# A change to a kernel

A Trainium2 kernel in raw Bass. Each change is traced through the code before it is run; then its result is given, and at the end why.

## The kernel

This version passes the check below. Parts that the changes do not touch are left out, as marked.

~~~python
from contextlib import ExitStack
import numpy as np
import concourse.bass as bass
from concourse import mybir
P = 128
ALU = mybir.AluOpType
ACT = mybir.ActivationFunctionType
F32 = mybir.dt.float32
F32R = mybir.dt.float32r
BF16 = mybir.dt.bfloat16
I32 = mybir.dt.int32
L = 3
EPS = 1e-5
FAR = 65536.0
APART = 1048576.0
EDGES = P - 1
def reach(eng, sem, count):
    if count > 0:
        eng.wait_ge(sem, count)
def build_program(nc, x, wT, bl, g, b, a_prelu, ident_in, const_in, edge_cols_in, edge_last_in, edge_rows_in,
                  edge_no_in, out):
    N, D = x.shape
    KC = D // P
    ET = edge_cols_in.shape[2]
    EP = ET * P
    NT = -(-(N + ET) // P)
    assert D == 512 and ET % 2 == 0 and NT > ET and N < 2 ** 15
    edge_units = [(t, t + 1) for t in range(0, ET, 2)]
    plain_units = [tuple(range(t, min(t + 2, NT))) for t in range(ET, NT, 2)]
    UL = len(edge_units) + len(plain_units)
    UNITS = L * UL
    def order(lead):
        left, gaps = len(plain_units) - lead - 1, len(edge_units) - 1
        first = [lead + left * i // gaps for i in range(gaps + 1)]
        units = plain_units[:lead]
        for i in range(gaps):
            units += [edge_units[i], *plain_units[first[i]:first[i + 1]]]
        return units + edge_units[-1:] + plain_units[-1:]
    LEAD = len(plain_units) - 2 * len(edge_units) + 1
    assert LEAD >= 20
    ORDERS = [order(LEAD)] * (L - 1) + [order(8)]
    AHEAD = [[sum(len(t) for t in units[:i]) for i in range(UL)] for units in ORDERS]
    MADE_AT = [{tiles[0]: l * UL + pos for pos, tiles in enumerate(units)} for l, units in enumerate(ORDERS)]
    EDGE_AT = [MADE_AT[l][tiles[0]] for l in range(L) for tiles in edge_units]
    class Unit:
        def __init__(self, no):
            self.no = no
            self.exists = 0 <= no < UNITS
            if not self.exists:
                return
            self.l, self.pos = divmod(no, UL)
            self.tiles = ORDERS[self.l][self.pos]
            self.n = len(self.tiles)
            self.edge = self.tiles[0] < ET
            self.ahead = NT * self.l + AHEAD[self.l][self.pos]
            self.upto = self.ahead + self.n
            self.r2, self.r3 = no % 2, no % 3
            self.eno = len(edge_units) * self.l + self.tiles[0] // 2
            self.ring, self.lap = self.pos % OB, self.pos // OB
            self.o_ahead, self.o_upto = self.ahead - NT * (L - 1), self.upto - NT * (L - 1)
    def uses(ring, n, below):
        return len(range(ring, below, n))
    h_dram = [nc.dram_tensor(f"h{l + 1}_scratch", [NT * P, D], F32).ap() for l in range(L - 1)]
    xp_dram = nc.dram_tensor("x_by_slot", [NT * P, D], F32).ap()
    node_dram = nc.dram_tensor("node_of_rank", [EP, 1], I32).ap()
    slot_dram = nc.dram_tensor("slot_of_node", [NT * P, 1], I32).ap()
    rowtab_dram = nc.dram_tensor("edge_row_table", [ET, 2 * P], F32).ap()
    with ExitStack() as ctx:
        def sb(name, shape, dt=F32, where=ctx):
            return where.enter_context(nc.sbuf_tensor(name, shape, dt))
        def sem(name):
            return ctx.enter_context(nc.semaphore(name))
        OB = 6
        wide = [P, KC, D]
        w_hi, w_lo = [None] * (2 * L), [None] * (2 * L)
        for w in range(2, 2 * L):
            w_hi[w], w_lo[w] = sb(f"w_hi{w}", wide, F32R), sb(f"w_lo{w}", wide, F32R)
        stage = sb("stage", wide)
        w_neg, bias_neg = sb("w_neg", [P, KC]), sb("bias_neg", [P, L])
        ident = sb("ident", [P, P])
        const = sb("const", [P, const_in.shape[1]])
        gain = sb("gain", [P, L, D])
        shift = sb("shift", [P, L, D])
        bias_rows = sb("bias_rows", [P, L, D])
        nought = sb("nought", [P, D], F32R)
        ones_full = sb("ones_full", [P, P], F32R)
        slope = sb("slope", [P, 1])
        sign = sb("sign", [P, 1])
        minus_half = sb("minus_half", [P, 4])
        eps = sb("eps", [P, 1])
        hin = [sb(f"hin{i}", [P, 2, D]) for i in range(3)]
        hT_hi = [sb(f"hT_hi{i}", [P, 2, KC, P], F32R) for i in range(2)]
        hT_lo = [sb(f"hT_lo{i}", [P, 2, KC, P], F32R) for i in range(2)]
        y = [sb(f"y{i}", [P, 2, D]) for i in range(2)]
        hout = [sb(f"hout{i}", [P, 2, D]) for i in range(3)]
        junk = [sb(f"junk{i}", [P, D]) for i in range(2)]
        ssq = [sb(f"ssq{i}", [P, 4]) for i in range(2)]
        veps = [sb(f"veps{i}", [P, 4]) for i in range(2)]
        rstd = [sb(f"rstd{i}", [P, 4]) for i in range(2)]
        osum = [sb(f"osum{i}", [P, 2]) for i in range(OB)]
        oneg = [sb(f"oneg{i}", [P, 2]) for i in range(OB)]
        omove = [sb(f"omove{i}", [P, 2]) for i in range(OB)]
        msg = [sb(f"msg{i}", [P, D]) for i in range(2)]
        rowtab = sb("rowtab", [P, 2, 2, P])
        same = [sb(f"same{i}", [P, P]) for i in range(2)]
        over = [sb(f"over{i}", [P, P]) for i in range(2)]
        sumT = [sb(f"sumT{i}", [P, KC, P]) for i in range(2)]
        sT_hi = [sb(f"sT_hi{i}", [P, KC, P], F32R) for i in range(2)]
        sT_lo = [sb(f"sT_lo{i}", [P, KC, P], F32R) for i in range(2)]
        edge_cols = sb("edge_cols", [P, 3, ET], I32)
        node_get = sb("node_get", [P, NT], I32)
        node_put = sb("node_put", [P, NT], I32)
        src_slot = sb("src_slot", [P, ET], I32)
        slot_int = sb("slot_int", [P, NT], I32)
        rank_row = sb("rank_row", [P, ET], I32)
        node_found = sb("node_found", [P, ET], I32)
        dcol = sb("dcol", [P, ET])
        ncol = sb("ncol", [P, ET])
        dlast = sb("dlast", [P, ET])
        is_end = sb("is_end", [P, ET])
        apart = sb("apart", [P, ET])
        offs = sb("offs", [P, ET])
        rank = sb("rank", [P, ET])
        total = sb("total", [P, 1])
        fcol = sb("fcol", [P, ET])
        key = sb("key", [P, ET])
        key_int = sb("key_int", [P, ET], I32)
        key_part = sb("key_part", [P, ET], I32)
        key_hi, key_lo = sb("key_hi", [P, ET]), sb("key_lo", [P, ET])
        zeros = sb("zeros", [P, ET])
        SHARE = 12
        shared_hi, shared_lo = sb("shared_hi", [P, SHARE]), sb("shared_lo", [P, SHARE])
        HB = 3
        room = sumT[0][:].rearrange("p k n -> p (k n)").bitcast(BF16)
        HW = NT + 1 + P
        tiles_above = [room[:, HW * i:HW * i + NT + 1] for i in range(HB)]
        places_from = [room[:, HW * i + NT + 1:HW * (i + 1)] for i in range(HB)]
        room = hout[0][:].rearrange("p j d -> p (j d)").bitcast(BF16)
        signs_above = [room[:, HW * i:HW * i + NT + 1] for i in range(HB)]
        signs_from = [room[:, HW * i + NT + 1:HW * (i + 1)] for i in range(HB)]
        short = sumT[1][:, 2:4, :].rearrange("p k n -> p (k n)").bitcast(BF16)
        tile_row, place_row = short[:, 0:NT + 1], short[:, NT + 1:HW]
        ones_short, twos_short = sb("ones_short", [P, P], BF16), sb("twos_short", [P, P], BF16)
        table = sb("table", [P, NT])
        table_int = sumT[1][:, 0, :].bitcast(I32)
        edge_rows = msg[0][0:ET, 0:3 * P].bitcast(I32).rearrange("t (c p) -> t c p", c=3)
        rowf = msg[1][0:ET, 0:3 * P].rearrange("t (c p) -> t c p", c=3)
        rows_out = rowtab[0:ET, 0, :, :]
        edge_no, first, run = over[1][0:ET, :], over[0][0:ET, :], same[0][0:ET, :]
        runs_ahead = sb("runs_ahead", [1, ET + 1])
        ahead_col = sb("ahead_col", [ET, 1])
        TRI, TILE_ROW, PLACE_ROW = 0, P, P + NT + 1
        EDGE_NO, SLOT_NO, DEAD = 2 * P + NT + 1, 2 * P + NT + 1 + ET, 2 * P + 2 * NT + 1 + ET
        tri = const[:, TRI:TRI + P]
        edge_no_col = const[:, EDGE_NO:EDGE_NO + ET]
        slot_no = const[:, SLOT_NO:SLOT_NO + NT]
        dead_far = const[:, DEAD:DEAD + ET]
        sb("up_to_128", [P, 32])
        early = ExitStack()
        for w in range(2):
            w_hi[w], w_lo[w] = sb(f"w_hi{w}", wide, F32R, early), sb(f"w_lo{w}", wide, F32R, early)
        early.close()
        o_sb = [sb(f"o_sb{i}", [P, 2, D]) for i in range(OB)]
        ps_t = ctx.enter_context(nc.psum_tensor("ps_t", [P, 2, D], F32))
        ps_z = [ctx.enter_context(nc.psum_tensor(f"ps_z{i}", [P, 2, D], F32)) for i in range(2)]
        ps_s = [ctx.enter_context(nc.psum_tensor(f"ps_s{i}", [P, D], F32)) for i in range(2)]
        count_a, count_b = ps_s[0][:, 0:NT], ps_s[1][:, 0:NT]
        ends_ahead, ends_in_all = ps_s[0][:, 2 * P:2 * P + ET], ps_s[1][:, 2 * P:2 * P + ET]
        last_runs, ahead_turned = ps_s[1][0:1, 3 * P:3 * P + ET], ps_s[1][0:ET, 3 * P + ET:3 * P + ET + 1]
        W_SLOT = {1: 3, 2: 24, 3: 32, 4: 40, 5: 48}
        W_DIAG = (2, 4)
        BATCH = 8
        BATCHES = -(-ET // BATCH)
        KNOWN_SLOT = [EDGE_AT[BATCH // 2 * b] - 4 for b in range(BATCHES)]
        EARLY, HALF = 18, 11
        NODE_SLOT = [2 + t if t < EARLY else EDGE_AT[(t - EARLY) // 2] + 1 + t % 2 for t in range(ET)]
        ROW_SLOT, SRC_AHEAD = 1, 5
        PLACES = [T + i for T in EDGE_AT[:len(edge_units)] for i in (0, 1, 2, 2)]
        REST = range(UL, EDGE_AT[len(edge_units)] - SRC_AHEAD - 1)
        LATER = NT - ET - len(PLACES)
        PLACES += [REST[i * len(REST) // LATER] for i in range(LATER)]
        EDGE_PLACES = (EDGE_AT[1:HALF] + [T + i for T in EDGE_AT[HALF:len(edge_units)] for i in range(3)]
                       + [UL - 1, UL - 1, UL - 1])
        PUT_SLOT = EDGE_PLACES[:ET] + PLACES
        assert all(NODE_SLOT[t] < KNOWN_SLOT[t // BATCH] < PUT_SLOT[t] for t in range(ET))
        assert len(PUT_SLOT) == NT and max(PUT_SLOT) < EDGE_AT[len(edge_units)] - SRC_AHEAD
        LATE = [Unit(no) for no in range(UNITS - 5, UNITS)]
        assert LATE[3].edge and LATE[4].n == 1
        def stats(T):
            last, old = Unit(T - 1), Unit(T - 4)
            if old.exists and (old.l < L - 1 or old.no >= LATE[0].no):
                old = Unit(-1)
            return last, old, slice(0 if last.exists else 2, 4 if old.exists else 2)
        ident_in_sem, const_in_sem = sem("ident_in_sem"), sem("const_in_sem")
        cols_in, rows_in, affine_in, bias_in = sem("cols_in"), sem("rows_in"), sem("affine_in"), sem("bias_in")
        stage_in, w_mean, w_high, w_low, w_diag, w_signed = (
            sem("stage_in"), sem("w_mean"), sem("w_high"), sem("w_low"), sem("w_diag"), sem("w_signed"))
        bias_mean, bias_moved, seeded, filled = sem("bias_mean"), sem("bias_moved"), sem("seeded"), sem("filled")
        ready, prep, small, row_step = sem("ready"), sem("prep"), sem("small"), sem("row_step")
        split_out, counted, count_read = sem("split_out"), sem("counted"), sem("count_read")
        signs_out, signs_counted, first_keys = sem("signs_out"), sem("signs_counted"), sem("first_keys")
        rowtab_stored, node_stored = sem("rowtab_stored"), sem("node_stored")
        nodes_found = [sem(f"nodes_found{b}") for b in range(BATCHES)]
        slots_put, src_found = sem("slots_put"), sem("src_found")
        nodes_known, table_turned, table_done = sem("nodes_known"), sem("table_turned"), sem("table_done")
        x_in = [[sem(f"x_in{i}_{j}") for j in range(2)] for i in range(3)]
        h_in = [sem(f"h_in{i}") for i in range(3)]
        xp_stored = [sem(f"xp_stored{i}") for i in range(3)]
        h_stored = [sem(f"h_stored{i}") for i in range(3)]
        turned, high, low, z_ready = sem("turned"), sem("high"), sem("low"), sem("z_ready")
        squared, veps_done, rstd_done = sem("squared"), sem("veps_done"), sem("rstd_done")
        gained, shifted, h_done, affine_signed = sem("gained"), sem("shifted"), sem("h_done"), sem("affine_signed")
        rt_in = sem("rt_in")
        m_in = [sem(f"m_in{j}") for j in range(2)]
        e_same, e_summed, e_carry, e_high, e_low = (
            sem("e_same"), sem("e_summed"), sem("e_carry"), sem("e_high"), sem("e_low"))
        xr_in = [sem(f"xr_in{i}") for i in range(OB)]
        o_put = [[sem(f"o_put{i}_{j}") for j in range(2)] for i in range(OB)]
        o_summed, o_mean, o_squared = sem("o_summed"), sem("o_mean"), sem("o_squared")
        o_move, o_done = sem("o_move"), sem("o_done")
        late_veps, late_rstd = sem("late_veps"), sem("late_rstd")
        def rows(dram, u):
            return dram[P * u.tiles[0]:P * (u.tiles[0] + u.n), :].rearrange("(j p) d -> p j d", p=P)
        def sync_program(sp):
            def load_weight(w):
                if w == 1:
                    sp.wait_ge(turned, 1)
                if w > 0:
                    sp.wait_ge(w_low, KC * w)
                sp.dma_start(stage[:], wT[w].rearrange("(c p) k -> p c k", p=P)).then_inc(stage_in, 16)
            def spread(vector, count):
                return vector.rearrange("(a d) -> a d", a=1).to_broadcast([count, vector.shape[0]])
            def store_x(u):
                if u.l > 0:
                    return
                for j in range(u.n):
                    sp.wait_ge(x_in[u.r3][j], 16 * (u.no // 3 + 1))
                sp.dma_start(rows(xp_dram, u), hin[u.r3][:, 0:u.n, :]).then_inc(xp_stored[u.r3], 16)
            def load_h(u):
                if u.l == 0:
                    return
                source = MADE_AT[u.l - 1][u.tiles[0]]
                sp.wait_ge(turned, u.no - 2)
                sp.wait_ge(h_stored[source % 3], 16 * (source // 3 + 1))
                if u.no - 3 < UL:
                    sp.wait_ge(xp_stored[u.r3], 16 * uses(u.r3, 3, UL))
                sp.dma_start(hin[u.r3][:, 0:u.n, :], rows(h_dram[u.l - 1], u)).then_inc(h_in[u.r3], 16)
            def load_rowtab(u):
                if not u.edge:
                    return
                if u.eno == 0:
                    sp.wait_ge(rowtab_stored, 16)
                reach(sp, e_same, 2 * u.eno)
                t = u.tiles[0]
                pair = rowtab_dram[t:t + 2, :].rearrange("(a t) c -> a (t c)", a=1)
                sp.dma_start(rowtab[:].rearrange("p j c e -> p (j c e)"),
                             pair.to_broadcast([P, 4 * P])).then_inc(rt_in, 16)
            def store_h(u):
                if u.l == L - 1:
                    return
                sp.wait_ge(h_done, u.no + 1)
                sp.dma_start(rows(h_dram[u.l], u), hout[u.r3][:, 0:u.n, :]).then_inc(h_stored[u.r3], 16)
            def load_residual(u):
                if u.l < L - 1:
                    return
                if u.pos == 0:
                    sp.wait_ge(z_ready, NT)
                    for r in range(3):
                        sp.wait_ge(xp_stored[r], 16 * uses(r, 3, UL))
                for j in range(2):
                    reach(sp, o_put[u.ring][j], 16 * u.lap)
                sp.dma_start(o_sb[u.ring][:, 0:u.n, :], rows(xp_dram, u)).then_inc(xr_in[u.ring], 16)
            sp.dma_start(edge_cols[:], edge_cols_in).then_inc(cols_in, 16)
# ... lines 274 to 287 left out
            for T in range(-5, UNITS + 3):
                for stage_, ahead in ((store_x, 2), (load_h, 3), (load_residual, -1), (load_rowtab, 5), (store_h, -3)):
                    u = Unit(T + ahead)
                    if u.exists:
                        stage_(u)
# ... lines 293 to 298 left out
        def tensor_program(pe):
            def count_tile(i):
                pe.wait_ge(split_out, i + 1)
                above, from_ = tiles_above[i % HB], places_from[i % HB]
                pe.matmul(count_a, twos_short[:], above[:, 0:NT], start=i == 0, stop=False)
                end = i == ET - SHARE - 1
                pe.matmul(count_a, from_, above[:, 1:NT + 1], start=False, stop=end)
                pe.matmul(count_b, from_, above[:, 0:NT], start=i == 0, stop=end).then_inc(counted, 1)
            def count_shared(i):
                pe.wait_ge(signs_out, i + 1)
                above, from_ = signs_above[i % HB], signs_from[i % HB]
                pe.matmul(count_a, ones_short[:], above[:, 0:NT], start=False, stop=False)
                pe.matmul(count_a, ones_short[:], above[:, 1:NT + 1], start=False, stop=False)
                pe.matmul(count_a, from_, above[:, 1:NT + 1], start=False, stop=False)
                pe.matmul(count_b, from_, above[:, 0:NT], start=False, stop=False).then_inc(signs_counted, 1)
            def turn(u):
                if u.l == 0:
                    for j in range(u.n):
                        pe.wait_ge(x_in[u.r3][j], 16 * (u.no // 3 + 1))
                else:
                    pe.wait_ge(h_in[u.r3], 16 * (u.no // 3 + 1 - uses(u.r3, 3, UL)))
                reach(pe, low, u.no)
                for j in range(u.n):
                    for k in range(KC):
                        mm = pe.transpose(ps_t[:, j, k * P:(k + 1) * P], hin[u.r3][:, j, k * P:(k + 1) * P], ident[:])
                mm.then_inc(turned, 1)
            def sum_messages(u, j):
                if not u.edge:
                    return
                if u.eno == 0:
                    pe.wait_ge(table_done, 1)
                    pe.wait_ge(row_step, 6)
                pe.wait_ge(e_same, 2 * u.eno + j + 1)
                pe.wait_ge(m_in[j], 16 * (u.eno + 1))
                reach(pe, e_carry, 2 * u.eno + j - 1)
                for k in range(KC):
                    mm = pe.matmul(ps_s[j][:, k * P:(k + 1) * P], msg[j][:, k * P:(k + 1) * P], same[j][:],
                                   start=True, stop=True)
                mm.then_inc(e_summed, 1)
            def mm3(acc, a_hi, a_lo, w, stop):
                for k in range(KC):
                    for a, ww in ((a_hi, w_hi[w]), (a_hi, w_lo[w]), (a_lo, w_hi[w])):
                        mm = pe.matmul(acc, a[:, k, :], ww[:, k, :], start=False, skip_group_check=True,
                                       stop=stop and k == KC - 1 and a is a_lo)
                return mm
            def product_self(u, j):
                if j >= u.n:
                    return
                if j == 0:
                    pe.wait_ge(low, u.no + 1)
                    if u.pos == 0:
                        pe.wait_ge(w_low, KC * (2 * u.l + 1))
                pe.wait_ge(filled, u.ahead + j + 1)
                mm = mm3(ps_z[u.r2][:, j, :], hT_hi[u.r2][:, j], hT_lo[u.r2][:, j], 2 * u.l, not u.edge)
                if not u.edge:
                    mm.then_inc(z_ready, 1)
            def product_mean(u, j):
                if not u.edge:
                    return
                if u.tiles[0] == 0 and j == 0:
                    pe.wait_ge(w_low, KC * (2 * u.l + 2))
                pe.wait_ge(e_low, 2 * u.eno + j + 1)
                mm3(ps_z[u.r2][:, j, :], sT_hi[j], sT_lo[j], 2 * u.l + 1, True).then_inc(z_ready, 1)
            def turn_table():
                pe.transpose(ps_s[0][0:ET, 0:P], table[:, 0:ET], ident[:]).then_inc(table_turned, 1)
            def idle_work(count):
                for _ in range(count):
                    pe.matmul(ps_z[1][:, 1, :], ones_full[:], nought[:], start=True, stop=True)
# ... lines 367 to 384 left out
            idle_work(24)
            turn(Unit(0))
            idle_work(8)
            for T in range(UNITS):
                ahead, u = Unit(T + 1), Unit(T)
                if T == 0:
                    product_self(u, 0)
# ... lines 392 to 407 left out
        def scalar_program(act):
            def center(w, c):
                act.wait_ge(stage_in, 16 * (w + 1))
                if w > 0:
                    act.wait_ge(squared, Unit(W_SLOT[w] + c).ahead)
                reach(act, w_signed, w - 1)
                reach(act, w_low, KC * (w - 1) + c + 1)
                nc.scalar.activation(junk[0][:], stage[:, c, :], ACT.Identity, scale=-1.0 / D,
                                     accum_out=w_neg[:, c:c + 1]).then_inc(w_mean, 1)
                act.wait_ge(w_mean, KC * w + c + 1)
                nc.scalar.activation(w_hi[w][:, c, :], stage[:, c, :], ACT.Identity,
                                     bias=w_neg[:, c:c + 1]).then_inc(w_high, 1)
            def center_bias(l):
                rows_, mean = bias_rows[:, l, :], bias_neg[:, l:l + 1]
                nc.scalar.activation(junk[0][:], rows_, ACT.Identity, scale=-1.0 / D, accum_out=mean).then_inc(bias_mean, 1)
                act.wait_ge(bias_mean, l + 1)
                nc.scalar.activation(rows_, rows_, ACT.Identity, bias=mean).then_inc(bias_moved, 1)
            def take_high(u):
                act.wait_ge(turned, u.no + 1)
                reach(act, z_ready, Unit(u.no - 2).upto if u.no >= 2 else 0)
                nc.scalar.copy(hT_hi[u.r2][:, 0:u.n].rearrange("p j k n -> p (j k n)"),
                               ps_t[:, 0:u.n, :].rearrange("p j d -> p (j d)")).then_inc(high, 1)
            def square(u, j):
                if j >= u.n:
                    return
                act.wait_ge(z_ready, u.ahead + j + 1)
                reach(act, veps_done, u.no - 1)
                reach(act, squared, Unit(u.no - 1).ahead + j + 1 if u.no > 0 else 0)
                nc.scalar.activation(junk[j][:], ps_z[u.r2][:, j, :], ACT.Square,
                                     accum_out=ssq[u.r2][:, j:j + 1]).then_inc(squared, 1)
            def variance(T):
                last, old, at = stats(T)
                if last.exists:
                    act.wait_ge(squared, last.upto)
                if old.exists:
                    act.wait_ge(o_squared, old.o_upto)
                reach(act, rstd_done, T - 2)
                nc.scalar.activation(veps[(T - 1) % 2][:, at], ssq[(T - 1) % 2][:, at], ACT.Identity, scale=1.0 / D,
                                     bias=eps[:, 0:1]).then_inc(veps_done, 1)
            def late_variance(u):
                act.wait_ge(o_squared, u.o_upto)
                if u.no - 2 >= LATE[0].no:
                    act.wait_ge(late_rstd, u.no - 2 - LATE[0].no + 1)
                else:
                    act.wait_ge(rstd_done, u.no + 2)
                at = slice(2, 4)
                nc.scalar.activation(veps[(u.no + 3) % 2][:, at], ssq[(u.no + 3) % 2][:, at], ACT.Identity, scale=1.0 / D,
                                     bias=eps[:, 0:1]).then_inc(late_veps, 1)
            def fill(u, j):
                if j >= u.n:
                    return
                if u.no >= 2:
                    before = Unit(u.no - 2)
                    act.wait_ge(gained, min(before.ahead + j + 1, before.upto))
                nc.scalar.copy(ps_z[u.r2][:, j, :], bias_rows[:, u.l, :]).then_inc(filled, 1)
            def take_sum_high(u, j):
                if not u.edge:
                    return
                act.wait_ge(e_carry, 2 * u.eno + j + 1)
                if u.eno > 0:
                    before = Unit(EDGE_AT[u.eno - 1])
                    act.wait_ge(z_ready, before.ahead + j + 1)
                nc.scalar.copy(sT_hi[j][:], sumT[j][:]).then_inc(e_high, 1)
            def out_square(u, j):
                if u.l < L - 1 or j >= u.n:
                    return
                act.wait_ge(o_mean, u.pos + 1)
                if u.pos == 0:
                    act.wait_ge(w_low, 2 * L * KC)
                if u.no - 2 >= LATE[0].no:
                    act.wait_ge(late_veps, u.no - 2 - LATE[0].no + 1)
                else:
                    reach(act, veps_done, u.no + 2)
                nc.scalar.activation(stage[:, 2 * u.r2 + j, :], o_sb[u.ring][:, j, :], ACT.Square, bias=oneg[u.ring][:, j:j + 1],
                                     accum_out=ssq[(u.no + 3) % 2][:, 2 + j:3 + j]).then_inc(o_squared, 1)
            def out_norm(u, j):
                if u.l < L - 1 or j >= u.n:
                    return
                act.wait_ge(o_move, u.pos + 1)
                nc.scalar.activation(o_sb[u.ring][:, j, :], o_sb[u.ring][:, j, :], ACT.Identity,
                                     scale=rstd[(u.no + 3) % 2][:, 2 + j:3 + j], bias=omove[u.ring][:, j:j + 1]).then_inc(o_done, 1)
# ... lines 489 to 501 left out
            for T in range(-1, UNITS - 1):
                last, ahead, u = Unit(T - 1), Unit(T + 1), Unit(T)
                if last.exists:
                    square(last, 1)
                if T > 0:
                    variance(T)
                if ahead.exists:
                    take_high(ahead)
                old = Unit(T - 4)
                if old.exists:
                    out_norm(old, 0)
                    out_norm(old, 1)
                if ahead.exists:
                    fill(ahead, 0)
                old = Unit(T - 3)
                if old.exists:
                    out_square(old, 0)
# ... lines 519 to 557 left out
        def gpsimd_program(pool):
            def add_diagonal(w):
                pool.wait_ge(stage_in, 16 * (w + 1))
                pool.wait_ge(ident_in_sem, 16)
                for c in range(KC):
                    diag = stage[:, c, c * P:(c + 1) * P]
                    ins = nc.gpsimd.tensor_tensor(diag, diag, ident[:], ALU.add)
                ins.then_inc(w_diag, 1)
            def gather_x(u):
                if u.l > 0:
                    return
                reach(pool, turned, u.no - 2)
                reach(pool, xp_stored[u.r3], 16 * (u.no // 3))
                if u.edge:
                    pool.wait_ge(nodes_known, 2 + u.tiles[-1] // BATCH)
                for j, t in enumerate(u.tiles):
                    pool.indirect_dma_start(hin[u.r3][:, j, :], None, x,
                                            bass.IndirectOffsetOnAxis(node_get[:, t:t + 1], 0)).then_inc(x_in[u.r3][j], 16)
            def find_source(u):
                if not u.edge or u.l != 1:
                    return
                if u.tiles[0] == 0:
                    pool.wait_ge(slots_put, 16 * NT)
                for t in u.tiles:
                    pool.indirect_dma_start(src_slot[:, t:t + 1], None, slot_dram,
                                            bass.IndirectOffsetOnAxis(edge_cols[:, 2, t:t + 1], 0)).then_inc(src_found, 16)
            def gather_messages(u):
# ... lines 585 to 588 left out
                if u.l > 0 and u.tiles[0] == 0:
                    for r in range(3):
                        pool.wait_ge(h_stored[r], 16 * uses(r, 3, UL * u.l))
                reach(pool, e_summed, 2 * u.eno)
                for j, t in enumerate(u.tiles):
                    index = edge_cols[:, 2, t:t + 1] if u.l == 0 else src_slot[:, t:t + 1]
# ... lines 595 to 610 left out
            def late_root(u):
                k = u.no - LATE[0].no
                pool.wait_ge(late_veps, k + 1)
                pool.wait_ge(o_done, Unit(u.no - 2).o_upto)
                nc.gpsimd.tensor_tensor(rstd[(u.no + 3) % 2][:, 2:4], veps[(u.no + 3) % 2][:, 2:4], minus_half[:, 2:4],
                                        ALU.pow).then_inc(late_rstd, 1)
                pool.wait_ge(late_rstd, k + 1)
                nc.gpsimd.tensor_tensor(omove[u.ring][:, 0:u.n], oneg[u.ring][:, 0:u.n],
                                        rstd[(u.no + 3) % 2][:, 2:2 + u.n], ALU.mult).then_inc(o_move, 1)
            def put_out(u):
                if u.l < L - 1:
                    return
                for j, t in enumerate(u.tiles):
                    pool.wait_ge(o_done, u.o_ahead + j + 1)
                    pool.indirect_dma_start(out, bass.IndirectOffsetOnAxis(node_put[:, t:t + 1], 0),
                                            o_sb[u.ring][:, j, :], None,
                                            bounds_check=N - 1, oob_is_err=False).then_inc(o_put[u.ring][j], 16)
            pool.wait_ge(nodes_known, 1)
            pool.wait_ge(cols_in, 16)
            for T in range(-3, UNITS - 1):
                if T > 0:
                    root(T)
                old = Unit(T - 5)
                if old.exists:
                    put_out(old)
                for stage_, ahead in ((gather_x, 3), (gather_messages, 3), (find_source, SRC_AHEAD)):
                    u = Unit(T + ahead)
                    if u.exists:
                        stage_(u)
# ... lines 640 to 657 left out
            a, b, c, d, e = LATE
            put_out(Unit(a.no - 1))
            root(UNITS - 1)
            late_root(a)
# ... lines 662 to 671 left out
            for ring in range(OB):
                for j in range(2):
                    pool.wait_ge(o_put[ring][j], 16 * len([p for p in range(ring, UL, OB) if len(ORDERS[L - 1][p]) > j]))
        def vector_program(dve):
            steps = [0, 0]
            def then(ins):
                steps[0] += 1
                ins.then_inc(prep, 1)
                dve.wait_ge(prep, steps[0])
            def then_row(ins):
                steps[1] += 1
                ins.then_inc(row_step, 1)
                dve.wait_ge(row_step, steps[1])
            def split_tile(i):
                reach(dve, counted, i - HB + 1)
                nc.vector.tensor_scalar(tiles_above[i % HB], tile_row, key_hi[:, i:i + 1], 2.0, ALU.is_gt, ALU.mult)
                nc.vector.tensor_scalar(places_from[i % HB], place_row, key_lo[:, i:i + 1], 2.0, ALU.is_ge,
                                        ALU.mult).then_inc(split_out, 1)
            def split_key():
                then(nc.vector.tensor_copy(key_int[:], key[:]))
                then(nc.vector.tensor_scalar(key_part[:], key_int[:], 7, None, ALU.arith_shift_right))
                then(nc.vector.tensor_copy(key_hi[:], key_part[:]))
                then(nc.vector.tensor_scalar(key_part[:], key_int[:], P - 1, None, ALU.bitwise_and))
                then(nc.vector.tensor_copy(key_lo[:], key_part[:]))
            def negate_key(hi, lo, hi_bias, lo_bias):
                then(nc.vector.tensor_scalar(hi_bias, hi, -1.0, -0.5, ALU.mult, ALU.add))
                return nc.vector.tensor_scalar(lo_bias, lo, -1.0, 0.5, ALU.mult, ALU.add)
            def split_weight(w, c):
                dve.wait_ge(w_high, KC * w + c + 1)
                nc.vector.scalar_tensor_tensor(w_lo[w][:, c, :], stage[:, c, :], w_neg[:, c:c + 1],
                                               w_hi[w][:, c, :].bitcast(F32), ALU.add, ALU.subtract).then_inc(w_low, 1)
            def find_edge_nodes(b):
                at = slice(BATCH * b, min(BATCH * (b + 1), ET))
                dve.wait_ge(nodes_found[b], 16 * len(range(ET)[at]))
                then(nc.vector.tensor_copy(offs[:, at], node_found[:, at]))
                then(nc.vector.tensor_tensor(fcol[:, at], dcol[:, at], offs[:, at], ALU.subtract))
                then(nc.vector.tensor_tensor(fcol[:, at], fcol[:, at], is_end[:, at], ALU.mult))
                then(nc.vector.tensor_tensor(offs[:, at], offs[:, at], fcol[:, at], ALU.add))
                then(nc.vector.tensor_scalar(node_get[:, at], offs[:, at], 0.0, float(N - 1), ALU.max, ALU.min))
                nc.vector.tensor_tensor(node_put[:, at], offs[:, at], dead_far[:, at], ALU.add).then_inc(nodes_known, 1)
            def take_low(u):
                dve.wait_ge(high, u.no + 1)
                nc.vector.tensor_tensor(hT_lo[u.r2][:, 0:u.n].rearrange("p j k n -> p (j k n)"),
                                        ps_t[:, 0:u.n, :].rearrange("p j d -> p (j d)"),
                                        hT_hi[u.r2][:, 0:u.n].rearrange("p j k n -> p (j k n)").bitcast(F32),
                                        ALU.subtract).then_inc(low, 1)
            def normal(u):
                dve.wait_ge(rstd_done, u.no + 1)
                reach(dve, h_done, u.no - 1)
                if u.no == 0:
                    dve.wait_ge(affine_signed, 2)
                for j in range(u.n):
                    nc.vector.scalar_tensor_tensor(y[u.r2][:, j, :], ps_z[u.r2][:, j, :], rstd[u.r2][:, j:j + 1],
                                                   gain[:, u.l, :], ALU.mult, ALU.mult).then_inc(gained, 1)
            def sign_affine():
                then(nc.vector.tensor_scalar(sign[:], slope[:], 1.0, -2.0, ALU.is_gt, ALU.mult))
                then(nc.vector.tensor_scalar(sign[:], sign[:], 1.0, None, ALU.add))
                nc.vector.tensor_scalar(shift[:], shift[:], sign[:, 0:1], None, ALU.mult).then_inc(affine_signed, 1)
                nc.vector.tensor_scalar(gain[:], gain[:], sign[:, 0:1], None, ALU.mult).then_inc(affine_signed, 1)
            def sign_weight(w):
                if w in W_DIAG:
                    dve.wait_ge(w_diag, W_DIAG.index(w) + 1)
                dve.wait_ge(stage_in, 16 * (w + 1))
                nc.vector.tensor_scalar(stage[:], stage[:], sign[:, 0:1], None, ALU.mult).then_inc(w_signed, 1)
            def add_shift(u):
                dve.wait_ge(gained, u.upto)
                moved = shift[:, u.l:u.l + 1, :].to_broadcast([P, u.n, D])
                nc.vector.tensor_tensor(y[u.r2][:, 0:u.n, :], y[u.r2][:, 0:u.n, :], moved, ALU.add).then_inc(shifted, 1)
            def prelu(u):
                dve.wait_ge(shifted, u.no + 1)
                if u.no - 3 < UL * (L - 1):
                    reach(dve, h_stored[u.r3], 16 * (u.no // 3))
                nc.vector.scalar_tensor_tensor(hout[u.r3][:, 0:u.n, :], y[u.r2][:, 0:u.n, :], slope[:, 0:1],
                                               y[u.r2][:, 0:u.n, :], ALU.mult, ALU.max).then_inc(h_done, 1)
            def compare(u):
                if not u.edge:
                    return
                dve.wait_ge(rt_in, 16 * (u.eno + 1))
                reach(dve, e_summed, 2 * u.eno)
                for j, t in enumerate(u.tiles):
                    nc.vector.scalar_tensor_tensor(over[j][:], rowtab[:, j, 0, :], dlast[:, t:t + 1], rowtab[:, j, 1, :],
                                                   ALU.is_equal, ALU.mult)
                    nc.vector.scalar_tensor_tensor(same[j][:], rowtab[:, j, 0, :], dcol[:, t:t + 1], rowtab[:, j, 1, :],
                                                   ALU.is_equal, ALU.mult).then_inc(e_same, 1)
            def carry(u, j):
                if not u.edge:
                    return
                dve.wait_ge(e_summed, 2 * u.eno + j + 1)
                if u.tiles[j] == 0:
                    nc.vector.tensor_copy(sumT[j][:].rearrange("p k n -> p (k n)"), ps_s[j][:]).then_inc(e_carry, 1)
                    return
                if u.eno == 0:
                    dve.wait_ge(node_stored, 16)
                dve.wait_ge(e_carry, 2 * u.eno + j)
                dve.wait_ge(e_same, 2 * u.eno + 2)
                for k in range(KC):
                    ins = nc.vector.scalar_tensor_tensor(sumT[j][:, k, :], over[j][:], sumT[1 - j][:, k, P - 1:P],
                                                         ps_s[j][:, k * P:(k + 1) * P], ALU.mult, ALU.add)
                ins.then_inc(e_carry, 1)
            def take_sum_low(u, j):
                if not u.edge:
                    return
                dve.wait_ge(e_high, 2 * u.eno + j + 1)
                nc.vector.tensor_tensor(sT_lo[j][:], sumT[j][:], sT_hi[j][:].bitcast(F32), ALU.subtract).then_inc(e_low, 1)
            def out_sum(u):
                if u.l < L - 1:
                    return
                dve.wait_ge(xr_in[u.ring], 16 * (u.lap + 1))
                dve.wait_ge(h_done, u.no + 1)
                for j in range(u.n):
                    nc.vector.scalar_tensor_tensor(o_sb[u.ring][:, j, :], hout[u.r3][:, j, :], sign[:, 0:1], o_sb[u.ring][:, j, :],
                                                   ALU.mult, ALU.add, accum_out=osum[u.ring][:, j:j + 1]).then_inc(o_summed, 1)
            def out_mean(u):
                if u.l < L - 1:
                    return
                dve.wait_ge(o_summed, u.o_upto)
                nc.vector.tensor_scalar(oneg[u.ring][:, 0:u.n], osum[u.ring][:, 0:u.n], -1.0 / D, None,
                                        ALU.mult).then_inc(o_mean, 1)
            for sums in ssq:
                nc.vector.memset(sums[:], 1.0)
            for sums in osum:
                nc.vector.memset(sums[:], 0.0)
            nc.vector.memset(ones_short[:], 1.0)
            nc.vector.memset(twos_short[:], 2.0)
            nc.vector.memset(zeros[:], 0.0)
            nc.vector.memset(runs_ahead[:, 0:1], 0.0)
            nc.vector.memset(minus_half[:], -0.5)
            nc.vector.memset(eps[:], EPS)
            nc.vector.memset(nought[:].bitcast(F32), 0.0)
            nc.vector.memset(ones_full[:].bitcast(F32), 1.0).then_inc(ready, 1)
            dve.wait_ge(cols_in, 16)
            then(nc.vector.tensor_copy(dcol[:], edge_cols[:, 0, :]))
            then(nc.vector.tensor_copy(ncol[:], edge_cols[:, 1, :]))
            then(nc.vector.tensor_tensor(is_end[:], dcol[:], ncol[:], ALU.not_equal))
            dve.wait_ge(const_in_sem, 16)
            then(nc.vector.tensor_scalar(apart[:], is_end[:], -APART, APART, ALU.mult, ALU.add))
            then(nc.vector.tensor_copy(tile_row, const[:, TILE_ROW:TILE_ROW + NT + 1]))
            then(nc.vector.tensor_copy(place_row, const[:, PLACE_ROW:PLACE_ROW + P]))
            dve.wait_ge(ready, 1)
            dve.wait_ge(small, 1)
            then(nc.vector.tensor_tensor_scan(offs[:], ends_in_all, zeros[:], 0.0, ALU.add, ALU.add))
            then(nc.vector.tensor_scalar(total[:], offs[:, ET - 1:ET], float(ET), None, ALU.add))
            then(nc.vector.tensor_tensor(rank[:], offs[:], ends_in_all, ALU.subtract))
            then(nc.vector.tensor_tensor(rank[:], rank[:], ends_ahead, ALU.add))
            then(nc.vector.tensor_tensor(fcol[:], dcol[:], rank[:], ALU.subtract))
            then(nc.vector.scalar_tensor_tensor(key[:], fcol[:], total[:, 0:1], apart[:], ALU.add, ALU.add))
            split_key()
            negate_key(key_hi[:, ET - SHARE:ET], key_lo[:, ET - SHARE:ET], shared_hi[:], shared_lo[:]).then_inc(first_keys, 1)
            for i in range(ET - SHARE):
                split_tile(i)
            then(nc.vector.tensor_scalar(table[:], slot_no, total[:, 0:1], float(P * SHARE // 2), ALU.subtract, ALU.add))
            dve.wait_ge(counted, ET - SHARE)
            dve.wait_ge(signs_counted, SHARE)
            then(nc.vector.scalar_tensor_tensor(table[:], count_a, 0.25, table[:], ALU.mult, ALU.add))
            then(nc.vector.scalar_tensor_tensor(table[:], count_b, -0.25, table[:], ALU.mult, ALU.add))
            then(nc.vector.tensor_copy(node_put[:, ET:NT], table[:, ET:NT]))
            nc.vector.tensor_scalar(node_get[:, ET:NT], table[:, ET:NT], float(N - 1), None, ALU.min).then_inc(nodes_known, 1)
            nc.vector.tensor_copy(slot_int[:], slot_no).then_inc(count_read, 1)
            for c in range(KC):
                split_weight(0, c)
            then(nc.vector.tensor_tensor(fcol[:], edge_no_col, rank[:], ALU.subtract))
            then(nc.vector.tensor_scalar(fcol[:], fcol[:], total[:, 0:1], float(EP - 1), ALU.add, ALU.min))
            then(nc.vector.tensor_copy(rank_row[:], fcol[:]))
            dve.wait_ge(table_turned, 1)
            nc.vector.tensor_copy(table_int[0:ET, :], ps_s[0][0:ET, 0:P]).then_inc(table_done, 1)
            for T in range(-1, UNITS - 1):
                last, ahead, u = Unit(T - 1), Unit(T + 1), Unit(T)
                old = Unit(T - 3)
                if T == 0:
                    dve.wait_ge(rows_in, 16 * 3)
                    then_row(nc.vector.tensor_copy(rowf, edge_rows))
                    then_row(nc.vector.tensor_tensor(first, rowf[:, 0, :], rowf[:, 1, :], ALU.not_equal))
                    then_row(nc.vector.tensor_tensor(first, first, edge_no, ALU.mult))
                    then_row(nc.vector.tensor_tensor_scan(run, first, first, 0.0, ALU.max, ALU.max))
                    dve.wait_ge(small, 2)
                    then_row(nc.vector.tensor_tensor_scan(runs_ahead[:, 1:ET + 1], last_runs, zeros[0:1, :],
                                                          0.0, ALU.max, ALU.max))
                    dve.wait_ge(small, 3)
                    then_row(nc.vector.tensor_copy(ahead_col[:], ahead_turned))
                if old.exists:
                    prelu(old)
                    out_sum(old)
                if u.exists:
                    take_sum_low(u, 0)
                    take_sum_low(u, 1)
                if ahead.exists:
                    carry(ahead, 0)
                    take_low(ahead)
                if old.exists:
                    out_mean(old)
                if last.exists:
                    normal(last)
                    add_shift(last)
                if Unit(T + 3).exists:
                    compare(Unit(T + 3))
                for w, at in W_SLOT.items():
                    if T == at - 1 and w > 1:
                        sign_weight(w)
                    if at <= T < at + KC:
                        split_weight(w, T - at)
                if ahead.exists:
                    carry(ahead, 1)
                if T == 0:
                    dve.wait_ge(affine_in, 16 * (2 * L + 1))
                    sign_affine()
                if T == ROW_SLOT:
                    then_row(nc.vector.tensor_scalar(run, run, ahead_col[:, 0:1], -1.0, ALU.max, ALU.mult))
                    then_row(nc.vector.scalar_tensor_tensor(first, edge_no, 1.0, run, ALU.add, ALU.add))
                    then_row(nc.vector.reciprocal(rows_out[:, 1, :], first))
                    nc.vector.memset(rows_out[:, 1, P - 1:P], 1.0)
                    then_row(nc.vector.tensor_tensor(run, rowf[:, 0, :], rowf[:, 2, :], ALU.not_equal))
                    then_row(nc.vector.scalar_tensor_tensor(first, rowf[:, 0, :], 1.0, run, ALU.add, ALU.mult))
                    then_row(nc.vector.tensor_scalar(rows_out[:, 0, :], first, -1.0, None, ALU.add))
                for b in range(BATCHES):
                    if T == KNOWN_SLOT[b]:
                        find_edge_nodes(b)
            a, b, c, d, e = LATE
            for u in (b, c, d, e):
                if u in (d, e):
                    normal(u)
                    add_shift(u)
                prelu(u)
                out_sum(u)
                out_mean(u)
        with nc.Block() as block:
            block.sync(sync_program)
            block.tensor(tensor_program)
            block.scalar(scalar_program)
            block.gpsimd(gpsimd_program)
            block.vector(vector_program)
def kernel(**inputs):
    import concourse.bacc as bacc
    from concourse.bass_utils import run_bass_kernel_spmd
    nc = bacc.Bacc("TRN2", target_bir_lowering=False, num_devices=1)
    arrays = {}
    def given(name, array):
        array = np.ascontiguousarray(array)
        arrays[f"in_{name}"] = array
        return nc.dram_tensor(f"in_{name}", array.shape, mybir.dt.from_np(array.dtype), kind="ExternalInput").ap()
    x_in, src_in, dst_in = inputs["x"], np.asarray(inputs["src"]), np.asarray(inputs["dst"])
    N, E = x_in.shape[0], src_in.shape[0]
    ET = -(-E // EDGES)
    ET += ET % 2
    NT = -(-(N + ET) // P)
    per_layer = lambda name: [given(f"{name}{l}", inputs[f"L0_gnn_{name}{l}"]) for l in range(L)]
    def tiled(vector, fill, end):
        full = np.full(ET * EDGES, fill, vector.dtype)
        full[:E] = vector
        full = full.reshape(ET, EDGES)
        return np.concatenate([full, full[:, -1:] if end is None else np.full((ET, 1), end, vector.dtype)], 1)
    after = np.append(dst_in[1:], np.int32(-5)).astype(np.int32)
    ahead = np.append(np.int32(-6), dst_in[:-1]).astype(np.int32)
    edge_cols = np.stack([tiled(dst_in, -3, -3).T, tiled(after, -3, -3).T, tiled(src_in, 0, 0).T], 1)
    d_row = tiled(dst_in, -2, None)
    p_row = tiled(ahead, -2, -2)
    p_row[:, -1] = d_row[:, -1]
    edge_rows = np.stack([d_row, p_row, tiled(after, -2, -7)], 1)
    number = np.arange(ET * EDGES, dtype=np.float32).reshape(ET, EDGES)
    number = np.concatenate([number, number[:, -1:]], 1)
    edge_last = np.append(np.float32(-9), d_row[:-1, -1].astype(np.float32)).astype(np.float32)
    same_row = lambda row: np.tile(np.asarray(row, np.float32), (P, 1))
    dead = np.zeros((P, ET), np.float32)
    dead[P - 1] = FAR
    const = np.concatenate([np.triu(np.ones((P, P), np.float32), 1), same_row(np.arange(NT + 1)), same_row(np.arange(P)),
                            number.T, np.arange(NT * P, dtype=np.float32).reshape(NT, P).T, dead], 1)
    x = given("x", x_in)
    wT = []
    for l in range(L):
        for side in ("r", "l"):
            wT.append(given(f"W{side}T{l}", np.asarray(inputs[f"L0_gnn_W{side}{l}"]).T))
    ident = given("ident", np.eye(P, dtype=np.float32))
    out = nc.dram_tensor("out", x.shape, F32, kind="ExternalOutput").ap()
# ... lines 944 to 949 left out
~~~

## The check

Each version is built for the chip and then run in the instruction-level simulator with its race detector on. The run must end, and the outputs must be finite and agree with the reference within bounds. A version can fail by a data race, a semaphore race, a deadlock, NaN or inf, wrong values, a read of memory that it has not written, or a refusal by the build. The simulator fills memory that was never written with NaN and refuses most reads of bytes that still belong to an earlier tile.

## Change 1, to the kernel above

~~~diff
--- before.py
+++ after.py
@@ -38,7 +38,7 @@
         return units + edge_units[-1:] + plain_units[-1:]
     LEAD = len(plain_units) - 2 * len(edge_units) + 1
     assert LEAD >= 20
-    ORDERS = [order(LEAD)] * (L - 1) + [order(8)]
+    ORDERS = [order(LEAD), order(30), order(8)]
     AHEAD = [[sum(len(t) for t in units[:i]) for i in range(UL)] for units in ORDERS]
     MADE_AT = [{tiles[0]: l * UL + pos for pos, tiles in enumerate(units)} for l, units in enumerate(ORDERS)]
     EDGE_AT = [MADE_AT[l][tiles[0]] for l in range(L) for tiles in edge_units]
@@ -175,7 +175,7 @@
         EARLY, HALF = 18, 11
         NODE_SLOT = [2 + t if t < EARLY else EDGE_AT[(t - EARLY) // 2] + 1 + t % 2 for t in range(ET)]
         ROW_SLOT, SRC_AHEAD = 1, 5
-        PLACES = [T + i for T in EDGE_AT[:len(edge_units)] for i in (0, 1, 2, 2)]
+        PLACES = [T + i for T in EDGE_AT[:len(edge_units)] for i in range(2)]
         REST = range(UL, EDGE_AT[len(edge_units)] - SRC_AHEAD - 1)
         LATER = NT - ET - len(PLACES)
         PLACES += [REST[i * len(REST) // LATER] for i in range(LATER)]
@@ -748,6 +748,7 @@
                     return
                 dve.wait_ge(rt_in, 16 * (u.eno + 1))
                 reach(dve, e_summed, 2 * u.eno)
+                reach(dve, e_carry, 2 * u.eno)
                 for j, t in enumerate(u.tiles):
                     nc.vector.scalar_tensor_tensor(over[j][:], rowtab[:, j, 0, :], dlast[:, t:t + 1], rowtab[:, j, 1, :],
                                                    ALU.is_equal, ALU.mult)
@@ -862,8 +863,6 @@
                 if last.exists:
                     normal(last)
                     add_shift(last)
-                if Unit(T + 3).exists:
-                    compare(Unit(T + 3))
                 for w, at in W_SLOT.items():
                     if T == at - 1 and w > 1:
                         sign_weight(w)
@@ -871,6 +870,8 @@
                         split_weight(w, T - at)
                 if ahead.exists:
                     carry(ahead, 1)
+                if Unit(T + 3).exists:
+                    compare(Unit(T + 3))
                 if T == 0:
                     dve.wait_ge(affine_in, 16 * (2 * L + 1))
                     sign_affine()
~~~

### Trace

1. Hunks in order.
 - `ORDERS`: layer 1 becomes `order(30)`. This moves `MADE_AT`, `EDGE_AT`, `AHEAD` and the edge spacing of layer 1.
 - `PLACES`: two puts per layer-0 edge unit instead of four. `LATER` follows, and so do `PUT_SLOT` and `slots_put`.
 - `compare` gains `reach(dve, e_carry, 2 * u.eno)`. Buffers: `over`, `same`, `rowtab`.
 - The call of `compare(Unit(T + 3))` moves below `carry(ahead, 1)`.

2. Sizes. N and E are not printed. The asserts and slices are met by, for example, ET=40, NT=157: 20 edge units, 59 plain, UL=79, LEAD=20, and 117 plain tiles make the last unit single. These numbers serve below. `order(30)`: left=28, gaps=19, `first[i]`=30+28*i//19, ending at 58. Count: 30+19+28+1+1=79, so no unit is lost. Edges sit at positions 30, 32, 34, 37, ..., 77. Spacing is 2 or 3, where `order(20)` always gave 3. In general left >= 2*ne-12 against ne-1 gaps, so with at least 20 edge units (which `EDGE_PLACES` needs to supply ET entries) spacing never reaches 1.

3. Does `load_h` wait for a store that SP issues later? It runs at T=no-3, and the store at T=source+3 comes later in a trip, so no-source must be at least 7. Layer 1 plain 29: source 34, no=108, distance 74. Layer 2 edge 0: source 109, no=166, distance 57. The last edge stays at position 77, distance 79. It closes by these distances.

4. Puts. `PLACES` starts with 40, LATER=157-40-40=77. `EDGE_AT[20]`=109, `REST`=range(79, 103), 24 trips. Last index 76*24//77=23, giving 102. The assert bound is 109-5=104: it holds. The first `find_source` of layer 1 is at pool T=104, where `pool.wait_ge(slots_put, 16 * NT)` needs all 157 puts; each has a slot of at most 102. `KNOWN_SLOT` and `EDGE_PLACES` use layer 0 and are unchanged. The put code itself is left out.

5. Compare at spacing 2: prev=109, u=111. `compare(u)` runs at T=108, the trip of `carry(109, ·)`. In its old place it would precede `carry(ahead, 1)`, overwriting `over[1]` before that read, and its `e_summed` wait would not protect it. Now the carry is issued first, and eno=21 waits `e_carry` >= 42, exactly the count after prev's second carry. The increment precedes the wait on the same queue, so it cannot block itself. At eno=0 `reach` skips; at spacing 3 the carry is one trip back.

6. Can PE overwrite or starve? `sum_messages(prev, 1)` needs `e_same` from `compare(prev)` at T=106, not from `compare(u)`. The sums of u into `ps_s[j]` wait `e_carry` >= 2*eno+j-1, so the bank's reader is done. `same[j]` is rewritten only after `e_summed` 2*eno. No cycle in the printed waits.

7. `rowtab`: SP loads for u at T=106 and waits `e_same` 2*eno, met at the end of DVE trip 106. Does that trip need something SP has not issued? `take_low(107)` needs `h_in`, issued at SP T=104; `prelu(103)` needs the store of unit 100, issued at SP T=103. Both earlier; no deadlock.

8. Pool: `gather_messages(111)` at T=108 waits `e_summed` for prev, one trip earlier relative to prev. `root(108)` already ran, which yields `gained` for unit 107 and so `fill(109)`. Nothing printed before prev's sums needs `root(109)`. `find_source(111)` is issued at T=106 and `gather_messages(109)` also at 106, earlier in the tuple, so a pool wait there on `src_found` precedes the next increments. That wait's line is left out.

9. `sumT` at spacing 2: `carry(111, 0)` at T=110 now precedes `normal(109)`, which used to come before it. `take_sum_low(109, ·)` read `sumT` at T=109. Afterwards that trip's `add_shift` waits `gained` from later DVE instructions; the Trainium skill gives VectorE a strict FIFO, so the earlier reads are complete. The ACT read is covered by `e_high`, and the previous carry by `e_carry`. `sT_hi` reuse waits `z_ready` of the preceding edge unit, and `sT_lo` follows through `e_high`.

10. Values: edge units stay ascending, so the carry chain is unchanged. The gather of layers 1 and 2 waits for the whole previous layer's `h_stored`, whatever the order.

11. Forecast: a pass. The riskiest new access is the write of `over[1]` by `compare` in the same trip as the carry that reads it; `reach(dve, e_carry, 2 * u.eno)` in the moved call closes it. Remaining doubt lies in the left-out PE, ACT and pool placements under spacing 2.

Verdict before the run: it passes the check (chance of passing: 80 in 100).

### Result

The version passed the check.

## Why change 1 passed

A near version failed with a data race:

~~~text
RaceCondition: Single-core race (core 0)
WRITE(over1) without proper synchronization with prior op READ(over1) which is DVE instruction #1001, but this WRITE is only synchronized with DVE instructions through #996.
Prior Instruction I-23971 : DVE TensorScalarPtr out=[dt.float32@sumT1_set+384:[[512, 128], [1, 128]]] in=[dt.float32@over1_set:[[128, 128], [1, 128]], dt.float32@sumT0_set+511:[[512, 128], [1, 1]], dt.float32@ps_s1_set+384:[[512, 128], [1, 128]]] op0=AluOpType.mult reverse0=False op1=AluOpType.add reverse1=False apply_transpose=False is_tensor_scalar_addr=False is_scalar_tensor_tensor=True is_tensor_tensor_scan=False negate_second_output=False  update:S[e_carry]++1
[cut]
~~~

From that version to this one:

~~~diff
--- before.py
+++ after.py
@@ -749,4 +749,5 @@
                 dve.wait_ge(rt_in, 16 * (u.eno + 1))
                 reach(dve, e_summed, 2 * u.eno)
+                reach(dve, e_carry, 2 * u.eno)
                 for j, t in enumerate(u.tiles):
                     nc.vector.scalar_tensor_tensor(over[j][:], rowtab[:, j, 0, :], dlast[:, t:t + 1], rowtab[:, j, 1, :],
~~~

The weakest place is `over[1]`. With `order(30)` some edge units of layer 1 stand two apart, so `compare(Unit(T + 3))` falls in the same trip as `carry(ahead, 1)` of the edge unit before it. That carry reads `over[j][:]` in four instructions; `compare` then writes it on the same queue. The added `reach(dve, e_carry, 2 * u.eno)` waits for the count that the carry's last instruction raises.

The near version lacks only this line. Its message names the pair: the read is the `TensorScalarPtr` into `sumT1_set+384`, the carry's `k` = 3 step, with update `e_carry`. It is DVE instruction #1001, and the write is ordered only through #996. The existing `reach(dve, e_summed, 2 * u.eno)` concerns PE's sums, which precede the carry.

The deciding rule comes from the message: program order on DVE does not count as completion. At spacing 3, the kernel before the change ran `compare` one trip after the carry. There `take_sum_low` had waited on `e_high`, which ACT raises only after waiting on `e_carry`. The layer of the failing pair is not printed; layer 1 is likely.

On a chip. No chip run of this version is shown, and a pass in the simulator leaves that open.

The trace in hindsight. The forecast was right. Step 5 decided it: `compare` for unit 111 and the carry of unit 109 share trip 108, and the wait for 42 equals that carry's second increment. Recounted: edge positions 30, 32, 34, 37; store distances 74 and 57; `LATER` 77, last index 23, slot 102 below 104.

Step 2's sizes are an example, since N and E are not printed. Steps 4 and 8 lean on left-out put and `src_found` lines, and step 11 left the PE, ACT and Pool placements open. The pass settles these for the simulator and the input it ran.

To carry over. When a schedule change brings a buffer's next write into the same trip as its last read on the same VectorE queue, check for a wait on the semaphore which that last read increments; a wait on the read's own producer is not enough.
